# A change to a kernel

A Trainium2 kernel in raw Bass. Each change is traced through the code before it is run; then its result is given, and at the end why.

## The inputs

From the reference program:

~~~python
kernel_name = 'mk_xattn_seq_d1_seqx_r4_30b351'
~~~

The reference program's inputs, by name, type and shape:

~~~text
x: float32 [128, 128, 320]
ctx_2048: float32 [128, 128, 512]
L0_xattn_to_q_w: float32 [320, 320]
L0_xattn_to_k_w: float32 [512, 320]
L0_xattn_to_v_w: float32 [512, 320]
L0_xattn_to_k_object_w: float32 [512, 320]
L0_xattn_to_v_object_w: float32 [512, 320]
L0_xattn_to_k_others_w: float32 [512, 320]
L0_xattn_to_v_others_w: float32 [512, 320]
L0_xattn_to_k_ip_w: float32 [512, 320]
L0_xattn_to_v_ip_w: float32 [512, 320]
L0_xattn_to_out_w: float32 [320, 320]
L0_xattn_to_out_b: float32 [320]
~~~

## The kernel

This version passes the check below.

~~~python
import concourse.bass as bass
from concourse import mybir
from contextlib import ExitStack
B, S, T = 128, 128, 128
C, CA = 320, 512
H = 20
D = C // H
SEGS = [(0, 77), (77, 81), (81, 85), (85, 128)]
NSEG = len(SEGS)
SCALE = 1.0 / float(D) ** 0.5
P = 128
NB = 4
G = B // NB
OH = 8
NO = NB * H // OH
NR = 2 * H // OH
QH = 4
NPAIR = NB // 2
SLOTS = 6
SLOT_RUNS = [(0, 3), (3, 2), (5, 1)]
KS = SLOTS * D
STORED = 16 * len(SLOT_RUNS)
VW = 2 * D
CK = CA // P
CX = 3
MKV = 2 * C // P
MK = 3
CT = C - 2 * P
SMALL = [1, 2]
LARGE = [0, 3]
SA, SE = SEGS[SMALL[0]][0], SEGS[SMALL[-1]][1]
NSM = SE - SA
N_SMALL = len(SMALL) * MKV
N_CONSTS = 5
N_PADS = 6
SEQ = [("kv", 3), ("kv", 4), ("q", 0), ("v", 0), ("q", 1), ("v", 1), ("q", 2), ("v", 2), ("kv", 0), ("v", 3),
       ("kv", 1), ("kv", 2)]
NJ = len(SEQ)
SPLITS = [("q", 0), ("q", 1), ("q", 2), ("kv", 0), ("kv", 1), ("kv", 2)]
NSP = len(SPLITS)
COPIES = [("kv", 3), ("kv", 4), ("v", 0), ("v", 1), ("v", 2), ("v", 3)]
NCP = len(COPIES)
PR = 3
PIECES = [(0, 0, ("kv", 3), 0), (0, 1, ("kv", 3), 1), (1, 0, ("kv", 4), 0), (2, 0, ("kv", 4), 1), (3, 0, ("q", 0), None),
          (3, 1, ("v", 0), None), (4, 1, ("q", 1), None), (5, 0, ("v", 1), None), (5, 1, ("q", 2), None),
          (6, 0, ("v", 2), None), (6, 1, ("kv", 0), 0), (7, 0, ("kv", 0), 1), (7, 1, ("v", 3), None),
          (8, 0, ("kv", 1), 0), (8, 1, ("kv", 1), 1), (9, 0, ("kv", 2), 0), (9, 1, ("kv", 2), 1)]
ENDS = [(n, at, job) for n, at, job, half in PIECES if half in (None, 1)]
VALUES_AT = {0: -2, 2: -1, 5: 0, 7: 1}
PROJECT_AT = {1: -2, 3: -1, 6: 0, 8: 1}
SPREAD_AT = {1: (0, 2), 3: (0, 3), 6: (1, 0), 8: (1, 1)}
XHI_AT, XLO_AT = [7, 8, 9], [8, 9, 9]
LAST_SLOTS = 4
FILLS = []
for _n in range(NO):
    if _n in VALUES_AT:
        FILLS.append((_n, "pv", VALUES_AT[_n]))
    FILLS += [(_n, "tr", (_n - 2, 0)), (_n, "tr", (_n - 2, 1))]
    if _n in PROJECT_AT:
        FILLS.append((_n, "y", PROJECT_AT[_n]))
def live(i, n):
    return not isinstance(i, int) or 0 <= i < n
def shift_of(job):
    return 1 if job in COPIES else 2
def jobs_of(turn):
    return [job for job in SEQ if live(turn + shift_of(job), G)]
def rank_of(turn, job):
    return jobs_of(turn).index(job) if isinstance(turn, int) else SEQ.index(job)
def job_count(turn, job):
    if not isinstance(turn, int):
        return len(jobs_of(-2)) + (turn + 1) * NJ + SEQ.index(job) + 1
    return sum(len(jobs_of(t)) for t in range(-2, turn)) + rank_of(turn, job) + 1
def bank_of(turn, job):
    return rank_of(turn, job) % 2
def previous_in_bank(turn, job):
    r = rank_of(turn, job)
    if r >= 2:
        return turn, (jobs_of(turn) if isinstance(turn, int) else SEQ)[r - 2]
    if isinstance(turn, int) and turn == -2:
        return None
    before = jobs_of(turn - 1) if isinstance(turn, int) else SEQ
    return turn - 1, before[r - 2]
def split_count(g, job):
    return g * NSP + SPLITS.index(job) + 1
def copy_count(g, job):
    return g * NCP + COPIES.index(job) + 1
def split_rows(n):
    return CT if SPLITS[n][1] == 2 else P
def heads_of(o):
    return [divmod(OH * o + i, H) for i in range(OH)]
def xattn_kernel(nc: bass.Bass, x, xT, cT, cT_small, wq, wk, wv, wko, wvo, wkt, wvt, wki, wvi, wo, bo, out):
    fp32 = mybir.dt.float32
    fp32r = mybir.dt.float32r
    bf16 = mybir.dt.bfloat16
    ALU = mybir.AluOpType
    ACT = mybir.ActivationFunctionType
    AX = mybir.AxisListType
    q_scr = nc.dram_tensor("q_scratch", [G, C * SLOTS, NB * S], bf16, kind="Internal").ap()
    k_scr = nc.dram_tensor("k_scratch", [G + 1, C * SLOTS, NB * T], bf16, kind="Internal").ap()
    small_scr = nc.dram_tensor("small_scratch", [G, P, MKV * NB * NSM], fp32, kind="Internal").ap()
    with ExitStack() as stack:
        def sb(name, shape, dt=fp32):
            return stack.enter_context(nc.sbuf_tensor(name, shape, dt))
        def banks(name, n=1):
            return stack.enter_context(nc.psum_tensor(name, [P, n * 512], fp32))
        def sem(name):
            return stack.enter_context(nc.semaphore(name))
        x_raw = sb("x_raw", [P, CX, NB * S])
        x_hi = sb("x_hi", [P, CX, NB * S], fp32r)
        x_lo = sb("x_lo", [P, CX, NB * S], fp32r)
        c_in = sb("c_in", [P, CK, NB, T])
        c_small = sb("c_small", [P, len(SMALL), CK, NB * B])
        x_res = sb("x_res", [P, 2, C])
        vT = sb("vT", [P, 3, NB, T])
        w_kv = sb("w_kv", [P, len(LARGE), CK, 2 * C])
        w_q = [sb(f"w_q{i}", [P, 3, 3 * P], fp32r) for i in range(2)]
        w_o = sb("w_o", [P, 3, C])
        small = sb("small", [P, MKV, NB, NSM])
        ident = sb("ident", [P, P])
        zero = sb("zero", [P, 1])
        parts = sb("parts", [P, PR, 3, NB * S], bf16)
        rest = sb("rest", [P, 2, NB * S])
        q_all = sb("q_all", [P, NPAIR * H * 2 * S], bf16)
        k_all = sb("k_all", [P, NPAIR * H * 2 * T], bf16)
        q_st, k_st = ([t[:, i * H * 2 * S:(i + 1) * H * 2 * S].rearrange("p (h b n) -> p h b n", h=H, b=2)
                       for i in range(NPAIR)] for t in (q_all, k_all))
        m_seg = sb("m_seg", [P, 2, OH, NSEG])
        probs = sb("probs", [P, NR * OH, T])
        pT = sb("pT", [P, NR * OH, S])
        v_new = sb("v_new", [P, NB, C])
        v_pad = sb("v_pad", [P, NB, H, VW])
        l_seg = sb("l_seg", [P, 2, OH, NSEG])
        rl = sb("rl", [P, 2, OH, NSEG])
        oT = sb("oT", [P, 3, S])
        y = sb("y", [P, 2, C])
        pT_flat = pT[:, :, :].rearrange("p h s -> p (h s)")
        w_small = pT_flat.rearrange("p (s k c) -> p s k c", s=len(SMALL), k=CK)
        small_all = probs[:, :, :].rearrange("p h t -> p (h t)")[:, 0:G * MKV * NB * NSM]\
            .rearrange("p (g m b t) -> p g m b t", g=G, m=MKV, b=NB)
        wq_raw = parts[:, :, :, :].rearrange("p r a n -> p (r a n)").bitcast(fp32)[:, 0:3 * C]\
            .rearrange("p (k c) -> p k c", k=3)
        v_flat = v_pad[:, :, :, :].rearrange("p b h w -> p (b h w)")
        s_ps = [banks(f"s_ps{i}", 2) for i in range(2)]
        job_ps = [banks(f"job_ps{i}") for i in range(2)]
        ring_ps = [banks(f"ring_ps{i}") for i in range(2)]
        w_q_loaded = sem("w_q_loaded")
        w_kv_loaded = sem("w_kv_loaded")
        w_o_loaded = sem("w_o_loaded")
        few_loaded = [sem(f"few_loaded{i}") for i in range(len(SMALL))]
        consts_made = sem("consts_made")
        pads_made = sem("pads_made")
        ident_made = sem("ident_made")
        x_loaded = sem("x_loaded")
        c_loaded = sem("c_loaded")
        x_hi_made = sem("x_hi_made")
        x_lo_made = sem("x_lo_made")
        w_hi_made = sem("w_hi_made")
        w_lo_made = sem("w_lo_made")
        small_filled = sem("small_filled")
        small_freed = sem("small_freed")
        small_stored = sem("small_stored")
        small_loaded = sem("small_loaded")
        job_filled = sem("job_filled")
        part_freed = sem("part_freed")
        copy_freed = sem("copy_freed")
        part1_made = sem("part1_made")
        part2_made = sem("part2_made")
        part3_made = sem("part3_made")
        parts_stored = [sem(f"parts_stored{i}") for i in range(PR)]
        stack_loaded = [sem(f"stack_loaded{i}") for i in range(NPAIR)]
        v_head_copied = sem("v_head_copied")
        v_spread = sem("v_spread")
        res_loaded = [sem(f"res_loaded{i}") for i in range(2)]
        s_filled = sem("s_filled")
        max_reduced = sem("max_reduced")
        shifted = sem("shifted")
        exp_done = sem("exp_done")
        l_made = sem("l_made")
        rl_made = sem("rl_made")
        scaled = sem("scaled")
        tr_filled = sem("tr_filled")
        tr_copied = sem("tr_copied")
        pv_filled = sem("pv_filled")
        oT_copied = sem("oT_copied")
        y_filled = sem("y_filled")
        y_made = sem("y_made")
        y_stored = [sem(f"y_stored{i}") for i in range(2)]
        block = stack.enter_context(nc.Block())
        def after(eng, s, value):
            if not isinstance(value, int) or value > 0:
                eng.wait_ge(s, value)
        def groups(eng, slot):
            def body(g):
                for n in range(NO):
                    slot(g, n)
            body(0)
            with eng.Fori(1, G - 3) as g:
                body(g)
            for g in range(G - 3, G):
                body(g)
            for n in range(LAST_SLOTS):
                slot(G, n)
        def ends(n, at):
            return [job for nn, a, job in ENDS if nn == n % NO and a == at]
        def ended(g, n, at):
            turn = g if n >= 0 else g - 1
            if isinstance(turn, int) and turn < 0:
                return []
            return [(turn, job) for job in ends(n, at) if live(turn + shift_of(job), G)]
        seg_w = [(wk, wv), (wko, wvo), (wkt, wvt), (wki, wvi)]
        EARLY_JOBS = [(-2, job) for job in jobs_of(-2)] + [(-1, job) for job in jobs_of(-1)]
        N_W_Q = 3
        W_FIRST = [(wq_raw[:, 0:2, :], w_q[0][:, 0:2, 0:C]), (wq_raw[P - CT:P, 2, :], w_q[0][P - CT:P, 2, 0:C]),
                   (wq_raw[0:CT, 2, :], w_q[1][0:CT, 2, 0:C])]
        W_SECOND = [(wq_raw[:, 0:2, :], w_q[0][:, 0:2, 0:C], w_q[1][:, 0:2, 0:C]),
                    (wq_raw[0:CT, 2, :], w_q[1][0:CT, 2, 0:C], w_q[0][0:CT, 2, 0:C])]
        @block.sync
        def _(sp):
            def load_c(g):
                if not (isinstance(g, int) and g == 0):
                    turn = g - 2
                    sp.wait_ge(job_filled, job_count(turn, ("kv", MKV - 1)))
                sp.dma_start(c_in[:, :, :, :].rearrange("p k b t -> p k (b t)"), cT[g]).then_inc(c_loaded, 16)
            def load_small(g):
                if isinstance(g, int) and g == 1:
                    sp.wait_ge(small_stored, 16)
                else:
                    turn = g - 2
                    sp.wait_ge(job_filled, job_count(turn, ("kv", MKV - 1)))
                sp.dma_start(small[:, :, :, :].rearrange("p m b t -> p (m b t)"), small_scr[g]).then_inc(small_loaded, 16)
            def load_x(g):
                after(sp, x_lo_made, g * CX)
                sp.dma_start(x_raw[:, :, :], xT[g]).then_inc(x_loaded, 16)
            def store_parts(g, n):
                kind, m = SPLITS[n]
                r = split_rows(n)
                scr = q_scr[g] if kind == "q" else k_scr[g + 1]
                sp.wait_ge(part3_made, g * NSP + n + 1)
                rows = scr[m * P * SLOTS:(m * P + r) * SLOTS, :].rearrange("(c s) n -> c s n", s=SLOTS)
                for run, (at, k) in enumerate(SLOT_RUNS):
                    if kind == "q":
                        src = parts[0:r, n % PR, run:run + 1, :].broadcast_to((r, k, NB * S))
                    else:
                        src = parts[0:r, n % PR, 0:k, :]
                    sp.dma_start(rows[:, at:at + k, :], src).then_inc(parts_stored[n % PR], 16)
            def load_pair(g, ahead, h):
                after(sp, s_filled, g * NO + ((ahead - 1) * NO + NR * (h + 1)))
                for i in range(PR):
                    sp.wait_ge(parts_stored[i], g * (NSP // PR * STORED) + (ahead + 1) * (NSP // PR * STORED))
                for st, scr, at in ((q_st, q_scr, 0), (k_st, k_scr, 1)):
                    sp.dma_start(st[h][0:KS, :, :, :].rearrange("r h b n -> r h (b n)"),
                                 scr[g + ahead + at, :, h * 2 * S:(h + 1) * 2 * S].rearrange("(h r) n -> r h n", r=KS))\
                      .then_inc(stack_loaded[h], 16)
            def load_res(b, i):
                sp.dma_start(x_res[:, i, :], x[b]).then_inc(res_loaded[i], 16)
            def finish(g, s):
                b = g * NB + s
                if live(b, B):
                    sp.wait_ge(y_made, b + 1)
                    sp.dma_start(out[b], y[:, s % 2, :]).then_inc(y_stored[s % 2], 16)
                    if live(b + 2, B):
                        load_res(b + 2, s % 2)
            def load_w(dst, s, which, loaded):
                i = SMALL.index(s) if s in SMALL else LARGE.index(s)
                sp.dma_start(dst[:, i, :, which * C:(which + 1) * C],
                             seg_w[s][which].rearrange("(k p) c -> p k c", p=P)).then_inc(loaded, 16)
            sp.dma_start(wq_raw[:, 0:2, :], wq[0:2 * P, :].rearrange("(k p) c -> p k c", p=P)).then_inc(w_q_loaded, 16)
            for at in (0, P - CT):
                sp.dma_start(wq_raw[at:at + CT, 2, :], wq[2 * P:C, :]).then_inc(w_q_loaded, 16)
            load_x(0)
            for i in range(len(SMALL)):
                sp.dma_start(c_small[:, i, :, :], cT_small[i]).then_inc(few_loaded[i], 16)
                for which in range(2):
                    load_w(w_small, SMALL[i], which, few_loaded[i])
            load_c(0)
            for which in range(2):
                for s in LARGE:
                    load_w(w_kv, s, which, w_kv_loaded)
            load_x(1)
            for n in range(3):
                store_parts(0, n)
            sp.dma_start(w_o[:, 0:2, :], wo[0:2 * P, :].rearrange("(k p) c -> p k c", p=P)).then_inc(w_o_loaded, 16)
            sp.dma_start(w_o[0:CT, 2, :], wo[2 * P:C, :]).then_inc(w_o_loaded, 16)
            sp.wait_ge(pads_made, N_PADS)
            sp.dma_start(w_o[CT:CT + 1, 2, :], bo.rearrange("(a c) -> a c", a=1)).then_inc(w_o_loaded, 16)
            for n in range(3, NSP):
                store_parts(0, n)
            load_pair(0, 0, 0)
            load_c(1)
            sp.wait_ge(small_freed, N_SMALL)
            sp.dma_start(small_scr.rearrange("g p n -> p g n"),
                         small_all[:, :, :, :, :].rearrange("p g m b t -> p g (m b t)")).then_inc(small_stored, 16)
            load_small(1)
            load_pair(0, 0, 1)
            for i in range(2):
                load_res(i, i)
            load_x(2)
            for n in range(4):
                store_parts(1, n)
            def body(g):
                if not (isinstance(g, int) and g + 3 >= G):
                    load_x(g + 3)
                if live(g + 1, G):
                    store_parts(g + 1, 4)
                    store_parts(g + 1, 5)
                finish(g, -2)
                if live(g + 2, G):
                    load_c(g + 2)
                    load_small(g + 2)
                if live(g + 1, G):
                    load_pair(g, 1, 0)
                finish(g, -1)
                if live(g + 2, G):
                    store_parts(g + 2, 0)
                    store_parts(g + 2, 1)
                finish(g, 0)
                if live(g + 2, G):
                    store_parts(g + 2, 2)
                if live(g + 1, G):
                    load_pair(g, 1, 1)
                finish(g, 1)
                if live(g + 2, G):
                    store_parts(g + 2, 3)
            body(0)
            with sp.Fori(1, G - 3) as g:
                body(g)
            for g in range(G - 3, G):
                body(g)
            finish(G, -2)
            finish(G, -1)
            for i in range(2):
                sp.wait_ge(y_stored[i], 16 * B // 2)
        @block.gpsimd
        def _(pool):
            for t in w_q:
                pool.memset(t[:, :, C:3 * P].bitcast(fp32), 0.0).then_inc(consts_made, 1)
            pool.memset(zero[:, :], 0.0).then_inc(consts_made, 1)
            pool.memset(ident[:, :], 0.0).then_inc(consts_made, 1)
            pool.memset(vT[0:P - CT, 0, :, :], 0.0).then_inc(consts_made, 1)
            pool.wait_ge(consts_made, N_CONSTS)
            pool.affine_select(out=ident[:, :], in_=ident[:, :], compare_op=ALU.not_equal, fill=1.0, base=0,
                               pattern=[[-1, P]], channel_multiplier=1).then_inc(ident_made, 1)
            def split(g, n):
                r = split_rows(n)
                src, dst = rest[0:r, n % 2, :], parts[0:r, n % PR, :, :]
                pool.wait_ge(part_freed, g * NSP + n + 1)
                after(pool, parts_stored[n % PR], (g * (NSP // PR) + n // PR) * STORED)
                pool.tensor_tensor(dst[:, 1, :], src, zero[0:r, :].broadcast_to((r, NB * S)), ALU.add)\
                    .then_inc(part2_made, 1)
                pool.wait_ge(part2_made, g * NSP + n + 1)
                pool.tensor_tensor(dst[:, 2, :], src, dst[:, 1, :], ALU.subtract).then_inc(part3_made, 1)
            def x_low(g, k):
                pool.wait_ge(x_hi_made, g * CX + k + 1)
                pool.tensor_tensor(x_lo[:, k, :], x_raw[:, k, :], x_hi[:, k, :].bitcast(fp32), ALU.subtract)\
                    .then_inc(x_lo_made, 1)
            def scale(g, o):
                n = g * NO + o
                pool.wait_ge(rl_made, n + 1)
                pr = probs[:, (o % NR) * OH:(o % NR + 1) * OH, :]
                r = rl[:, o % 2, :, :]
                for s in LARGE:
                    a, e = SEGS[s]
                    pool.tensor_tensor(pr[:, :, a:e], pr[:, :, a:e], r[:, :, s:s + 1].broadcast_to((P, OH, e - a)), ALU.mult)
                v = pr[:, :, SA:SE].rearrange("p h (a t) -> p h a t", a=len(SMALL))
                rs = r[:, :, SMALL[0]:SMALL[-1] + 1].rearrange("p h (a t) -> p h a t", t=1)
                pool.tensor_tensor(v, v, rs.broadcast_to((P, OH, len(SMALL), NSM // len(SMALL))), ALU.mult)\
                    .then_inc(scaled, 1)
            for n, (raw, first, second) in enumerate(W_SECOND):
                pool.wait_ge(w_hi_made, len(W_FIRST))
                after(pool, w_lo_made, n)
                pool.tensor_tensor(second, raw, first.bitcast(fp32), ALU.subtract).then_inc(w_lo_made, 1)
            pool.wait_ge(w_lo_made, len(W_SECOND))
            for k in range(CX):
                x_low(0, k)
            pool.wait_ge(x_lo_made, CX)
            for n in range(3):
                split(0, n)
            for k in range(CX):
                x_low(1, k)
            for n in range(3, NSP):
                split(0, n)
            for n in range(3):
                split(1, n)
            for k in range(CX):
                x_low(2, k)
            for n in range(3, NSP):
                split(1, n)
            def slot(g, n):
                if live(g * NO + n - 1, G * NO):
                    scale(g if n else g - 1, (n - 1) % NO)
                for at in range(2):
                    for turn, job in ended(g, n - 2, at):
                        if job in SPLITS:
                            split(turn + 2, SPLITS.index(job))
                for k in range(CX):
                    if XLO_AT[k] == n and live(g + 3, G):
                        x_low(g + 3, k)
            groups(pool, slot)
        @block.scalar
        def _(act):
            def evacuate(turn, job):
                kind, i = job
                g = turn + shift_of(job)
                ps = job_ps[bank_of(turn, job)]
                act.wait_ge(job_filled, job_count(turn, job))
                if kind == "v":
                    after(act, v_spread, (g - 1) * NB + i + 1)
                    act.activation(v_new[:, i, :], ps[:, P - CT:3 * P], ACT.Copy).then_inc(copy_freed, 1)
                elif job in COPIES:
                    act.activation(vT[:, i - 2, :, :], ps[:, :].rearrange("p (b t) -> p b t", b=NB), ACT.Copy)\
                       .then_inc(copy_freed, 1)
                else:
                    m = SPLITS.index(job)
                    r = split_rows(m)
                    after(act, parts_stored[m % PR], (g * (NSP // PR) + m // PR) * STORED)
                    act.activation(parts[0:r, m % PR, 0, :], ps[0:r, :], ACT.Copy).then_inc(part1_made, 1)
                    if job == ("kv", 2):
                        act.activation(vT[CT:P, 0, :, :], ps[CT:P, :].rearrange("p (b t) -> p b t", b=NB), ACT.Copy)\
                           .then_inc(v_head_copied, 1)
            def x_high(g, k):
                if k == 0:
                    act.wait_ge(x_loaded, (g + 1) * 16)
                    if not (isinstance(g, int) and g == 0):
                        act.wait_ge(job_filled, job_count(g - 3, ("q", 2)))
                act.activation(x_hi[:, k, :], x_raw[:, k, :], ACT.Copy).then_inc(x_hi_made, 1)
            def exponent(g, o):
                act.wait_ge(shifted, g * NO + o + 1)
                pr = probs[:, (o % NR) * OH:(o % NR + 1) * OH, :]
                act.activation(pr, pr, ACT.Exp, scale=SCALE).then_inc(exp_done, 1)
            def copy_pT(g, o, q, i):
                act.wait_ge(tr_filled, 2 * (g * NO + o) + q + 1)
                if q == 0:
                    after(act, pv_filled, g * NB + 2 * (o // NR) - 1 + (0 if o % NR < 2 else 1))
                h = (o % NR) * OH + q * QH
                act.activation(pT[:, h:h + QH, :], ring_ps[i][:, :].rearrange("p (h s) -> p h s", h=QH), ACT.Copy)\
                   .then_inc(tr_copied, 1)
            def copy_oT(b, i):
                act.wait_ge(pv_filled, b + 1)
                after(act, y_filled, b)
                act.activation(oT[:, 0:2, :], ring_ps[i][:, 0:2 * S].rearrange("p (k s) -> p k s", k=2), ACT.Copy)
                act.activation(oT[0:CT, 2, :], ring_ps[i][0:CT, 2 * S:3 * S], ACT.Copy).then_inc(oT_copied, 1)
            def spread(g, i):
                act.wait_ge(copy_freed, copy_count(g, ("v", i)))
                after(act, pv_filled, (g - 1) * NB + i + 1)
                dst = v_pad[:, i, :, :].rearrange("p (a e) (f d) -> p a (e f) d", e=2, f=2)
                act.activation(dst[:, :, 0:4:3, :], v_new[:, i, :].rearrange("p (a e d) -> p a e d", e=2, d=D), ACT.Copy)\
                   .then_inc(v_spread, 1)
            act.wait_ge(consts_made, 2)
            act.wait_ge(w_q_loaded, 16 * N_W_Q)
            for raw, first in W_FIRST:
                act.activation(first, raw, ACT.Copy).then_inc(w_hi_made, 1)
            for k in range(CX):
                x_high(0, k)
            act.wait_ge(w_lo_made, len(W_SECOND))
            act.wait_ge(consts_made, N_CONSTS)
            act.wait_ge(pads_made, N_PADS)
            for turn, job in EARLY_JOBS:
                evacuate(turn, job)
                if job == ("q", 2):
                    for k in range(CX):
                        x_high(turn + 3, k)
            spread(0, 0)
            spread(0, 1)
            def slot(g, n):
                if live(g, G):
                    exponent(g, n)
                for turn, job in ended(g, n - 1, 1):
                    evacuate(turn, job)
                for at, (nn, kind, what) in enumerate(FILLS):
                    if nn != n:
                        continue
                    if kind == "pv" and live(g * NB + what, B):
                        copy_oT(g * NB + what, at % 2)
                    if kind == "tr" and live(g * NO + what[0], G * NO):
                        copy_pT(g if what[0] >= 0 else g - 1, what[0] % NO, what[1], at % 2)
                for turn, job in ended(g, n, 0):
                    evacuate(turn, job)
                if n in SPREAD_AT:
                    ahead, i = SPREAD_AT[n]
                    if live(g + ahead, G):
                        spread(g + ahead, i)
                for k in range(CX):
                    if XHI_AT[k] == n and live(g + 3, G):
                        x_high(g + 3, k)
            groups(act, slot)
        @block.vector
        def _(dve):
            def octet(o):
                return s_ps[o % 2][:, :].rearrange("p (h t) -> p h t", h=OH)
            def reduce_max(g, o):
                sc = octet(o)
                dve.wait_ge(s_filled, g * NO + o + 1)
                for k in LARGE:
                    a, e = SEGS[k]
                    dve.tensor_reduce(m_seg[:, o % 2, :, k:k + 1], sc[:, :, a:e], axis=AX.X, op=ALU.max)\
                       .then_inc(max_reduced, 1)
                dve.tensor_reduce(m_seg[:, o % 2, :, SMALL[0]:SMALL[-1] + 1],
                                  sc[:, :, SA:SE].rearrange("p h (a t) -> p h a t", a=len(SMALL)),
                                  axis=AX.X, op=ALU.max).then_inc(max_reduced, 1)
            def shift(g, o):
                n = g * NO + o
                sc = octet(o)
                pr = probs[:, (o % NR) * OH:(o % NR + 1) * OH, :]
                after(dve, tr_filled, 2 * (n - NR + 1))
                for c, k in enumerate(LARGE):
                    a, e = SEGS[k]
                    dve.wait_ge(max_reduced, 3 * n + c + 1)
                    dve.tensor_tensor(pr[:, :, a:e], sc[:, :, a:e],
                                      m_seg[:, o % 2, :, k:k + 1].broadcast_to((P, OH, e - a)), ALU.subtract)
                dve.wait_ge(max_reduced, 3 * n + 3)
                m = m_seg[:, o % 2, :, SMALL[0]:SMALL[-1] + 1].rearrange("p h (a t) -> p h a t", t=1)
                dve.tensor_tensor(pr[:, :, SA:SE].rearrange("p h (a t) -> p h a t", a=len(SMALL)),
                                  sc[:, :, SA:SE].rearrange("p h (a t) -> p h a t", a=len(SMALL)),
                                  m.broadcast_to((P, OH, len(SMALL), NSM // len(SMALL))), ALU.subtract)\
                   .then_inc(shifted, 1)
            def subtract_part(turn, job):
                g, m = turn + 2, SPLITS.index(job)
                r = split_rows(m)
                ps = job_ps[bank_of(turn, job)]
                dve.wait_ge(part1_made, g * NSP + m + 1)
                after(dve, part3_made, g * NSP + m - 1)
                dve.tensor_tensor(rest[0:r, m % 2, :], ps[0:r, :], parts[0:r, m % PR, 0, :], ALU.subtract)\
                   .then_inc(part_freed, 1)
            def sum_up(g, o):
                n = g * NO + o
                pr = probs[:, (o % NR) * OH:(o % NR + 1) * OH, :]
                dve.wait_ge(exp_done, n + 1)
                for s in LARGE:
                    a, e = SEGS[s]
                    dve.tensor_reduce(l_seg[:, o % 2, :, s:s + 1], pr[:, :, a:e], axis=AX.X, op=ALU.add)
                dve.tensor_reduce(l_seg[:, o % 2, :, SMALL[0]:SMALL[-1] + 1],
                                  pr[:, :, SA:SE].rearrange("p h (a t) -> p h a t", a=len(SMALL)),
                                  axis=AX.X, op=ALU.add).then_inc(l_made, 1)
            def invert(g, o):
                n = g * NO + o
                dve.wait_ge(l_made, n + 1)
                after(dve, scaled, n - 1)
                dve.reciprocal(rl[:, o % 2, :, :], l_seg[:, o % 2, :, :]).then_inc(rl_made, 1)
            def add_residual(g, s, i):
                b = g * NB + s
                dve.wait_ge(y_filled, b + 1)
                dve.wait_ge(res_loaded[s % 2], (g * (NB // 2) + s // 2 + 1) * 16)
                after(dve, y_stored[s % 2], (g * (NB // 2) + s // 2) * 16)
                dve.tensor_tensor(y[:, s % 2, :], ring_ps[i][:, 0:C], x_res[:, s % 2, :], ALU.add).then_inc(y_made, 1)
            dve.memset(k_all[KS:P, :].bitcast(fp32), 0.0).then_inc(pads_made, 1)
            dve.memset(q_all[KS:P, :].bitcast(fp32), 0.0).then_inc(pads_made, 1)
            dve.memset(w_o[CT:P, 2, :], 0.0).then_inc(pads_made, 1)
            dve.memset(oT[CT:P, 2, :], 0.0).then_inc(pads_made, 1)
            dve.memset(v_flat, 0.0).then_inc(pads_made, 1)
            dve.wait_ge(pads_made, N_PADS - 1)
            dve.memset(oT[CT:CT + 1, 2, :], 1.0).then_inc(pads_made, 1)
            def copy_small(n):
                m, i = n // len(SMALL), n % len(SMALL)
                dve.wait_ge(small_filled, n + 1)
                k = SEGS[SMALL[i]][0] - SA
                dve.tensor_copy(small_all[:, :, m, :, k:k + NB].rearrange("p g b t -> p t g b"),
                                ring_ps[n % 2][:, :].rearrange("p (t g b) -> p t g b", t=NB, g=G)).then_inc(small_freed, 1)
            for turn, job in EARLY_JOBS:
                if (turn, job) == (-2, ("kv", 0)):
                    for n in range(len(SMALL) * MK):
                        copy_small(n)
                if (turn, job) == (-1, ("kv", 3)):
                    for n in range(len(SMALL) * MK, N_SMALL):
                        copy_small(n)
                if job in SPLITS:
                    subtract_part(turn, job)
            dve.wait_ge(small_stored, 16)
            reduce_max(0, 0)
            shift(0, 0)
            def slot(g, n):
                gg, o = (g, n + 1) if n + 1 < NO else (g + 1, 0)
                if live(gg, G):
                    reduce_max(gg, o)
                for at, (nn, kind, what) in enumerate(FILLS):
                    if nn == (n - 1) % NO and kind == "y" and live(g * NB + what, B):
                        add_residual(g + what // NB, what % NB, at % 2)
                for turn, job in ended(g, n - 1, 0):
                    if job in SPLITS:
                        subtract_part(turn, job)
                if live(gg, G):
                    shift(gg, o)
                if live(g, G):
                    sum_up(g, n)
                for turn, job in ended(g, n - 1, 1):
                    if job in SPLITS:
                        subtract_part(turn, job)
                if live(g, G):
                    invert(g, n)
            groups(dve, slot)
            add_residual(G - 1, NB - 1, [i for i, f in enumerate(FILLS) if f[1:] == ("y", -1)][0] % 2)
        @block.tensor
        def _(pe):
            def small_job(n):
                m, i = n // len(SMALL), n % len(SMALL)
                after(pe, small_freed, n - 1)
                if n < len(SMALL):
                    pe.wait_ge(few_loaded[i], 16 * 3)
                for k in range(CK):
                    last = pe.matmul(ring_ps[n % 2][:, :], w_small[:, i, k, m * P:(m + 1) * P], c_small[:, i, k, :],
                                     start=(k == 0), stop=(k == CK - 1))
                last.then_inc(small_filled, 1)
            def wait_bank(turn, job):
                before = previous_in_bank(turn, job)
                if before is not None:
                    t, other = before
                    g = t + shift_of(other)
                    if other in SPLITS:
                        pe.wait_ge(part_freed, split_count(g, other))
                    else:
                        pe.wait_ge(copy_freed, copy_count(g, other))
                    if other == ("kv", 2):
                        pe.wait_ge(v_head_copied, g + 1)
            def work(turn, job, half=None):
                kind, i = job
                g = turn + shift_of(job)
                ps = job_ps[bank_of(turn, job)]
                first = isinstance(turn, int) and turn < 0
                if half in (None, 0):
                    wait_bank(turn, job)
                if kind == "kv":
                    dst = ps[:, :].rearrange("p (b t) -> p b t", b=NB)
                    if i == 0 and half in (None, 0):
                        pe.wait_ge(c_loaded, (g + 1) * 16)
                    for l, s in enumerate(LARGE):
                        if half in (None, l):
                            a, e = SEGS[s]
                            for k in range(CK):
                                last = pe.matmul(dst[:, :, a:e], w_kv[:, l, k, i * P:(i + 1) * P], c_in[:, k, :, a:e],
                                                 start=(k == 0), stop=(k == CK - 1))
                    if half in (None, 1):
                        if first:
                            pe.wait_ge(small_freed, len(SMALL) * (i + 1))
                            few = small_all[:, g, i, :, :]
                        else:
                            if i in (0, MK):
                                pe.wait_ge(small_loaded, g * 16)
                            few = small[:, i, :, :]
                        last = pe.matmul(dst[:, :, SA:SE], ident[:, :], few, start=True, stop=True)
                elif kind == "q":
                    if i == 0:
                        pe.wait_ge(x_lo_made, (g + 1) * CX)
                    for k in range(2):
                        for a, c in ((0, 0), (0, 1), (1, 0)):
                            pe.matmul(ps[:, :], w_q[a][:, k, i * P:(i + 1) * P], (x_hi, x_lo)[c][:, k, :],
                                      start=(k == 0 and (a, c) == (0, 0)), stop=False)
                    for c in range(2):
                        last = pe.matmul(ps[:, :], w_q[0][:, 2, i * P:(i + 1) * P], (x_hi, x_lo)[c][:, 2, :],
                                         start=False, stop=(c == 1))
                else:
                    if i == 0:
                        pe.wait_ge(copy_freed, copy_count(g, ("kv", MKV - 1)))
                        pe.wait_ge(v_head_copied, g + 1)
                    for k in range(3):
                        last = pe.transpose(ps[:, k * P:(k + 1) * P], vT[:, k, i, :], ident[:, :])
                if half in (None, 1):
                    last.then_inc(job_filled, 1)
            def scores(g, o):
                n = g * NO + o
                if o % NR == 0:
                    pe.wait_ge(stack_loaded[o // NR], (g + 1) * 16 * 2)
                after(pe, shifted, n - 1)
                for i, (s, h) in enumerate(heads_of(o)):
                    last = pe.matmul(s_ps[o % 2][:, i * T:(i + 1) * T], q_st[s // 2][:, h, s % 2, :],
                                     k_st[s // 2][:, h, s % 2, :], start=True, stop=True)
                last.then_inc(s_filled, 1)
            def wait_ring(g, at):
                while True:
                    at -= 2
                    if at < 0:
                        at, g = at + len(FILLS), g - 1
                    if isinstance(g, int) and g < 0:
                        return
                    _, kind, what = FILLS[at]
                    if kind == "tr" and live(g * NO + what[0], G * NO):
                        pe.wait_ge(tr_copied, 2 * (g * NO + what[0]) + what[1] + 1)
                        return
                    if kind == "pv" and live(g * NB + what, B):
                        pe.wait_ge(oT_copied, g * NB + what + 1)
                        return
                    if kind == "y" and live(g * NB + what, B):
                        pe.wait_ge(y_made, g * NB + what + 1)
                        return
            def transpose_p(g, o, q, i):
                pe.wait_ge(scaled, g * NO + o + 1)
                for k in range(QH):
                    last = pe.transpose(ring_ps[i][:, k * S:(k + 1) * S], probs[:, (o % NR) * OH + q * QH + k, :],
                                        ident[:, :])
                last.then_inc(tr_filled, 1)
            def values(g, s, i):
                b = g * NB + s
                pe.wait_ge(v_spread, b + 1)
                pe.wait_ge(tr_copied, 2 * (g * NO + NR * (s // 2)) + (5 if s % 2 == 0 else 10))
                for k in range(3):
                    for e in range(2):
                        for a in range(4 if k < 2 else 2):
                            h = OH * k + 2 * a + e
                            last = pe.matmul(ring_ps[i][a * VW:(a + 1) * VW, k * S:(k + 1) * S], v_pad[:, s, h, :],
                                             pT[:, (s % 2) * H + h, :], start=(e == 0), stop=(e == 1))
                last.then_inc(pv_filled, 1)
            def project(b, i):
                pe.wait_ge(oT_copied, b + 1)
                for k in range(3):
                    last = pe.matmul(ring_ps[i][:, 0:C], oT[:, k, :], w_o[:, k, :], start=(k == 0), stop=(k == 2))
                last.then_inc(y_filled, 1)
            pe.wait_ge(w_lo_made, len(W_SECOND))
            pe.wait_ge(pads_made, N_PADS)
            pe.wait_ge(ident_made, 1)
            for turn, job in EARLY_JOBS:
                if (turn, job) == (-2, ("kv", 0)):
                    for n in range(len(SMALL) * MK):
                        small_job(n)
                    pe.wait_ge(w_kv_loaded, 16 * 4)
                if (turn, job) == (-1, ("kv", 3)):
                    for n in range(len(SMALL) * MK, N_SMALL):
                        small_job(n)
                work(turn, job)
            pe.wait_ge(small_freed, N_SMALL)
            pe.wait_ge(w_o_loaded, 16 * 3)
            for o in range(2):
                scores(0, o)
            def slot(g, n):
                gg, o = (g, n + 2) if n + 2 < NO else (g + 1, n + 2 - NO)
                if live(gg, G):
                    scores(gg, o)
                for at, (nn, kind, what) in enumerate(FILLS):
                    if nn != n:
                        continue
                    if kind == "pv" and live(g * NB + what, B):
                        wait_ring(g, at)
                        values(g + what // NB, what % NB, at % 2)
                    if kind == "tr" and live(g * NO + what[0], G * NO):
                        wait_ring(g, at)
                        transpose_p(g if what[0] >= 0 else g - 1, what[0] % NO, what[1], at % 2)
                    if kind == "y" and live(g * NB + what, B):
                        wait_ring(g, at)
                        project(g * NB + what, at % 2)
                    if kind == "tr" and what[1] == 0:
                        for nnn, a, job, half in PIECES:
                            if (nnn, a) == (n, 0) and live(g + shift_of(job), G) and live(g, G):
                                work(g, job, half)
                for nnn, a, job, half in PIECES:
                    if (nnn, a) == (n, 1) and live(g + shift_of(job), G) and live(g, G):
                        work(g, job, half)
            groups(pe, slot)
_X = "L0_xattn_"
_INS = ["x", "xT", "cT", "cT_small"] + [_X + n for n in (
    "to_q_w", "to_k_w", "to_v_w", "to_k_object_w", "to_v_object_w", "to_k_others_w", "to_v_others_w",
    "to_k_ip_w", "to_v_ip_w", "to_out_w", "to_out_b")]
def kernel(**inputs):
    import numpy as _np
    import concourse.bacc as _bacc
    from concourse import mybir as _mybir
    from concourse.bass_utils import run_bass_kernel_spmd as _run
    x = _np.asarray(inputs["x"])
    ctx = _np.asarray(inputs["ctx_2048"])
    by_channel = x.reshape(G, NB * S, C).transpose(0, 2, 1)
    xT = _np.concatenate([by_channel, by_channel[:, 2 * P:C]], axis=1)
    laid_out = dict(inputs)
    laid_out["xT"] = xT.reshape(G, CX, P, NB * S).transpose(0, 2, 1, 3)
    laid_out["cT"] = ctx.reshape(G, NB * T, CK, P).transpose(0, 3, 2, 1)
    laid_out["cT_small"] = ctx[:, SA:SE].reshape(B, len(SMALL), NB, CK, P).transpose(1, 4, 3, 2, 0)\
        .reshape(len(SMALL), P, CK, NB * B)
    nc = _bacc.Bacc("TRN2", target_bir_lowering=False, num_devices=1)
    arrays, args = {}, []
    for name in _INS:
        a = _np.ascontiguousarray(laid_out[name])
        arrays[f"in_{name}"] = a
        args.append(nc.dram_tensor(f"in_{name}", a.shape, _mybir.dt.from_np(a.dtype), kind="ExternalInput").ap())
    args.append(nc.dram_tensor("out_0", (B, S, C), _mybir.dt.float32, kind="ExternalOutput").ap())
    xattn_kernel(nc, *args)
    r = _run(nc, [arrays], core_ids=[0])
    return r.results[0]["out_0"]
~~~

## The check

Each version is built for the chip and then run in the instruction-level simulator with its race detector on. The run must end, and the outputs must be finite and agree with the reference within bounds. A version can fail by a data race, a semaphore race, a deadlock, NaN or inf, wrong values, a read of memory that it has not written, or a refusal by the build. The simulator fills memory that was never written with NaN and refuses most reads of bytes that still belong to an earlier tile.

## Change 1, to the kernel above

~~~diff
--- before.py
+++ after.py
@@ -379,12 +379,10 @@
                 x_low(1, k)
             for n in range(3, NSP):
                 split(0, n)
-            for n in range(3):
+            for n in range(NSP):
                 split(1, n)
             for k in range(CX):
                 x_low(2, k)
-            for n in range(3, NSP):
-                split(1, n)
             def slot(g, n):
                 if live(g * NO + n - 1, G * NO):
                     scale(g if n else g - 1, (n - 1) % NO)
@@ -456,11 +454,13 @@
             act.wait_ge(pads_made, N_PADS)
             for turn, job in EARLY_JOBS:
                 evacuate(turn, job)
-                if job == ("q", 2):
+                if (turn, job) == (-2, ("q", 2)):
                     for k in range(CX):
-                        x_high(turn + 3, k)
+                        x_high(1, k)
             spread(0, 0)
             spread(0, 1)
+            for k in range(CX):
+                x_high(2, k)
             def slot(g, n):
                 if live(g, G):
                     exponent(g, n)
@@ -562,10 +562,12 @@
                 if (turn, job) == (-1, ("kv", 3)):
                     for n in range(len(SMALL) * MK, N_SMALL):
                         copy_small(n)
+                if (turn, job) == EARLY_JOBS[-1]:
+                    reduce_max(0, 0)
                 if job in SPLITS:
                     subtract_part(turn, job)
             dve.wait_ge(small_stored, 16)
-            reduce_max(0, 0)
+            dve.wait_ge(job_filled, len(EARLY_JOBS))
             shift(0, 0)
             def slot(g, n):
                 gg, o = (g, n + 1) if n + 1 < NO else (g + 1, 0)
@@ -574,17 +576,14 @@
                 for at, (nn, kind, what) in enumerate(FILLS):
                     if nn == (n - 1) % NO and kind == "y" and live(g * NB + what, B):
                         add_residual(g + what // NB, what % NB, at % 2)
-                for turn, job in ended(g, n - 1, 0):
-                    if job in SPLITS:
-                        subtract_part(turn, job)
+                for at in range(2):
+                    for turn, job in ended(g, n - 1, at):
+                        if job in SPLITS:
+                            subtract_part(turn, job)
                 if live(gg, G):
                     shift(gg, o)
                 if live(g, G):
                     sum_up(g, n)
-                for turn, job in ended(g, n - 1, 1):
-                    if job in SPLITS:
-                        subtract_part(turn, job)
-                if live(g, G):
                     invert(g, n)
             groups(dve, slot)
             add_residual(G - 1, NB - 1, [i for i, f in enumerate(FILLS) if f[1:] == ("y", -1)][0] % 2)
@@ -713,11 +712,12 @@
                 if (turn, job) == (-1, ("kv", 3)):
                     for n in range(len(SMALL) * MK, N_SMALL):
                         small_job(n)
+                if (turn, job) == EARLY_JOBS[-1]:
+                    pe.wait_ge(small_freed, N_SMALL)
+                    pe.wait_ge(w_o_loaded, 16 * 3)
+                    for o in range(2):
+                        scores(0, o)
                 work(turn, job)
-            pe.wait_ge(small_freed, N_SMALL)
-            pe.wait_ge(w_o_loaded, 16 * 3)
-            for o in range(2):
-                scores(0, o)
             def slot(g, n):
                 gg, o = (g, n + 2) if n + 2 < NO else (g + 1, n + 2 - NO)
                 if live(gg, G):
~~~

### Trace

1. The diff, hunk by hunk.
 - Pool prologue: all six `split(1, n)` now precede `x_low(2, k)`. It touches `parts`, `rest`, `x_lo`, `part3_made` and `x_lo_made`.
 - ScalarE prologue: `x_high(1, k)` stays after (-2, q2). `x_high(2, k)` moves behind all evacuations and both spreads. It touches `x_hi` and `x_hi_made`.
 - DVE prologue: `reduce_max(0, 0)` moves before the last `subtract_part`, and a wait on `job_filled` is added before `shift(0, 0)`.
 - DVE slot: the subtraction for `at` = 1 moves before `shift`, and `invert` follows `sum_up` directly.
 - PE prologue: `scores(0, 0)` and `scores(0, 1)` with their two waits move before the last early job.

2. The early list. `jobs_of(-2)` keeps jobs with shift 2: q0, q1, q2, kv0, kv1, kv2 (6 jobs). `jobs_of(-1)` keeps all 12. `len(EARLY_JOBS)` is 18, and the last is (-1, kv2), rank 11, bank 1. `job_filled` reaches 18 only when that job is done.

3. PE hunk: can `scores(0, 0)` start before (-1, kv2)? It waits `small_freed` >= 10, and DVE makes the last copies before handling (-1, kv3). `w_o_loaded` >= 48 needs only `pads_made` 6. `stack_loaded[0]` >= 32 needs `load_pair(0, 0, 0)`, which waits `parts_stored[i]` >= 96, the six stores of group 0. Those come from turn -2 alone. Pool makes the last three of them after `x_low(1)`, which needs `x_hi_made` 6, issued by ScalarE after (-2, q2) once `load_x(1)` (`x_lo_made` >= 3) lands. No term needs (-1, kv2), so there is no cycle.
 The `shifted` waits are for -1 and 0, so `after` emits none. The targets `s_ps[0]` and `s_ps[1]` are separate tensors from `job_ps`. The zero rows of `q_all` and `k_all` are covered by `pe.wait_ge(pads_made, N_PADS)`.

4. What did the old order protect? `small_all` is a view of `probs`. Job (-1, kv2) reads `few = small_all[:, g, i, :, :]` with g = 1, i = 2, that is elements from (1*5+2)*4*NSM = 7*4*8 = 224 for 32 elements. `shift(0, 0)` writes `probs[:, 0:8, :]`, 1024 elements, which covers them. Formerly `s_filled` 1 implied that all early jobs had completed; now it does not. The new line `dve.wait_ge(job_filled, len(EARLY_JOBS))` restores the order exactly, since the increment is on the last matmul of that job. PE matmuls complete in program order, as the Trainium skill's TensorE page states, so 18 covers every earlier reader too. The DMA reader is covered by the retained `dve.wait_ge(small_stored, 16)`.
 `reduce_max(0, 0)` writes only `m_seg`, which aliases nothing.

5. DVE early hunk: does it cycle with PE? DVE waits `s_filled` 1 before the subtraction of (-1, kv2). PE needs DVE for the preceding kv1 job only through kv0's `part_freed`, already given. Then kv2 waits v3's `copy_freed` from ScalarE. ScalarE's evacuation of kv1 waits `parts_stored[1]` >= 144, from `store_parts(1, 1)`. SP reaches that after the small store, `load_small(1)`, `load_pair(0, 0, 1)` and `load_x(2)`, which waits `x_lo_made` 6, already made by `x_low(1)`. Nothing there waits for PE's last job.

6. Moved `x_high(2)`: could someone need it earlier? It waits `x_loaded` 48 and `job_filled` >= 6+6+1 = 13. SP's `load_x(3)` waits 9 as well, and stands behind `store_parts(1, 0..3)` but before `store_parts(1, 4)`. Pool must therefore finish `split(1, 4)` and `split(1, 5)` without the stores of 4 and 5: they wait `parts_stored[1]` and `[2]` >= 144, met by the stores of (1, 1) and (1, 2), both ahead of `load_x(3)`. ScalarE's kv2 evacuation waits the same 144. No cycle forms.
 The overwrite of `x_lo` is ordered after PE's (-1, q2), since `x_low(2)` waits `x_hi_made` 7, which follows the 13 wait.

7. Rest buffer in the prologue: `subtract_part(-1, kv2)` has m = 5 and waits `part3_made` >= 6+5-1 = 10, which is `split(1, 3)`. Pool no longer waits for x_low(2) before it, so this comes easier than before.

8. DVE slot: which jobs move? Splits ending with `at` 1 are q1 (slot 4), q2 (5), kv1 (8) and kv2 (9), subtracted in DVE slots 5, 6, 9 and 0 of the next turn. The subtraction now blocks `shift(n+1)`. Does `part1_made` need `shift(n+1)`?
 ScalarE slot n runs `exponent(g, n)` first, needing `shift(n)`, made in DVE slot n-1. The evacuation follows immediately and waits PE slot n-1. PE slot n-1 starts with scores n+1, needing `shifted` >= n, that is shift(n-1). Its transposes take octet n-3, whose `scaled` needs invert(n-3). None needs shift(n+1).

9. The storage waits of those evacuations, middle turn g.
 - q1 (m = 1) needs store (g+1, 4), behind `load_x(g+3)`, whose x_low(g+2) ended in turn g-1 (for g = 0, in the prologue).
 - q2 needs store (g+1, 5), from Pool slot 1.
 - kv1 needs store (g+2, 1), behind `load_pair(g, 1, 0)` (`s_filled` 10g+5, PE slot 2) and `finish(g, -1)`, made in DVE slot 4.
 - kv2 needs store (g+2, 2), behind `finish(g, 0)`; that projection is in slot 6, added in DVE slot 7.
 All precede the blocked shift. `load_pair(g, 1, 1)` stands after (g+2, 2), so it is not in the chain.

10. Their `part3_made` waits: q1 needs the split of the previous turn's kv2 in Pool slot 1; q2 needs split of q0 in Pool slot 5; kv1 needs q2's in Pool slot 7; kv2 needs kv0's in Pool slot 9, behind `scale` of octet 8, whose `invert` is DVE slot 8. kv2 is handled in slot 10, so the order holds.

11. `invert` after `sum_up`: a same-engine read of `l_seg` needs a semaphore, and `dve.wait_ge(l_made, n + 1)` is kept. `after(dve, scaled, n - 1)` still guards `rl`. The indent places `invert` under the same `live(g, G)`.

12. First and last trips: in slot (0, 0), `ended(0, -1, at)` returns an empty list; in turn G no job is live. Subtractions keep their relative order, since no slot has both an `at` 0 and an `at` 1 split out of order, so the `part_freed` counts agree with Pool and `wait_bank`.

13. Weighing. The riskiest new access is the `shift(0, 0)` write into `probs` over `small_all` while PE may still read it; `dve.wait_ge(job_filled, len(EARLY_JOBS))` closes it. The second risk, a cycle through the earlier subtraction, did not form in any chain followed. The forecast is a pass.

Verdict before the run: it passes the check (chance of passing: 92 in 100).

### Result

The version passed the check. It also gave the right result on a Trainium2 chip.

## Why change 1 passed

A near version failed with a data race:

~~~text
RaceCondition: Single-core race (core 0)
WRITE(probs) without proper synchronization with prior op READ(probs) which is PE instruction #188, but this WRITE is only synchronized with PE instructions through #171.
Prior Instruction I-3348 :  PE Matmult wait:S[small_freed]>=6 out=[dt.float32@job_ps1_set+77:[[512, 128], [128, 4], [1, 8]]] in=[dt.float32@probs_set+224:[[5120, 128], [1, 32]], dt.float32@ident_set:[[128, 128], [1, 128]]] start_tensor_calc=True stop_tensor_calc=True tile_size=(128, 128) tile_position=(0, 0)  update:S[job_filled]++1
[cut]
~~~

From that version to this one:

~~~diff
--- before.py
+++ after.py
@@ -564,9 +564,10 @@
                         copy_small(n)
                 if (turn, job) == EARLY_JOBS[-1]:
-                    dve.wait_ge(small_stored, 16)
                     reduce_max(0, 0)
-                    shift(0, 0)
                 if job in SPLITS:
                     subtract_part(turn, job)
+            dve.wait_ge(small_stored, 16)
+            dve.wait_ge(job_filled, len(EARLY_JOBS))
+            shift(0, 0)
             def slot(g, n):
                 gg, o = (g, n + 1) if n + 1 < NO else (g + 1, 0)
~~~

The easiest place to break was `shift(0, 0)`. It writes octet 0 of `probs`, 1024 elements per partition. `small_all` is a view of the same bytes. PE's last early job, (-1, ("kv", 2)), reads `few = small_all[:, g, i, :, :]` with g = 1, i = 2, which starts at (1*5+2)*4*8 = 224 and is 32 elements long.

In the kernel before the change, `scores(0, 0)` came after every early job, so its `s_filled` increment, which `reduce_max` waits for, also covered that read. The change puts both `scores` calls in front of the job, so `s_filled` covers only earlier PE work. `dve.wait_ge(job_filled, len(EARLY_JOBS))` waits for 18, which the job's last matmul brings. `shift(0, 0)` also stands behind `subtract_part` of (-1, kv2) now, whose `part1_made` wait follows ScalarE's own wait for `job_filled` 18, so the order holds by that path too.

The near version ran `shift(0, 0)` straight after `reduce_max(0, 0)`, without this wait and before that `subtract_part`. Its message names the PE matmult reading `probs_set+224`, 32 elements, waiting `small_freed` >= 6 and updating `job_filled`: that very job, #188. The write was ordered only through #171, likely the end of `scores(0, 0)`. The `small_stored` wait stood there too and orders the DMA's read, not that job's.

The deciding rule comes from the code's aliasing and from the message. That a wait on the last matmul covers earlier ones rests on the Trainium skill's TensorE page: matmuls complete in program order.

The trace in hindsight. The forecast was right. Step 4 decided it: the alias, offset 224 and the `job_filled` wait match the message's pair exactly. Two uses of "only" are too narrow, and neither changes the verdict. In step 3, `w_o_loaded` >= 48 needs more than `pads_made` 6, since on SP those loads also stand behind `load_x(1)` and `store_parts(0, 0..2)`, which wait `x_lo_made` 3 and `part3_made` 1 to 3. In step 5, PE's (-1, kv1) also waits `small_freed` >= 4 from DVE, given long before. Recounted: 18 early jobs; `parts_stored` 96 and 144; `job_filled` 13; `part3_made` 10; DVE slots 5, 6, 9 and the next turn's 0. The pass settles, for the simulator, steps 5 to 10: no cycle forms through the moved `reduce_max`, the late `x_high(2, k)` or the earlier subtractions. The chip run gave the right result as well. No step rested on left-out lines.

To carry over. When a consumer's trigger is moved ahead of earlier work on the producing engine, list every buffer that work still reads, aliased views included, and find a wait that covers that work's completion before the first overwrite.
